# A change to a kernel

A Trainium2 kernel in raw Bass. Each change is traced through the code before it is run; then its result is given, and at the end why.

## The inputs

The reference program's inputs, by name, type and shape:

~~~text
x: float32 [6250, 256]
src: int32 [200000]
dst: int32 [200000]
edge_weight: float32 [200000]
L0_gnn_weight: float32 [256, 256]
L0_gnn_bias: float32 [256]
L0_mix_Wq: float32 [256, 256]
L0_mix_bq: float32 [256]
L0_mix_Wk: float32 [256, 256]
L0_mix_bk: float32 [256]
L0_mix_Wv: float32 [256, 256]
L0_mix_bv: float32 [256]
L0_mix_Wo: float32 [256, 256]
L0_mix_bo: float32 [256]
L0_mix_W1: float32 [256, 1024]
L0_mix_b1: float32 [1024]
L0_mix_W2: float32 [1024, 256]
L0_mix_b2: float32 [256]
L0_mix_ln1_g: float32 [256]
L0_mix_ln1_b: float32 [256]
L0_mix_ln2_g: float32 [256]
L0_mix_ln2_b: float32 [256]
L0_ffn_gamma: float32 [256]
L0_ffn_beta: float32 [256]
L0_ffn_Wr: float32 [256, 8]
L0_ffn_br: float32 [8]
L0_ffn_W1: float32 [8, 256, 512]
L0_ffn_b1: float32 [8, 512]
L0_ffn_W2: float32 [8, 512, 256]
L0_ffn_b2: float32 [8, 256]
~~~

## The kernel

This version passes the check below. Parts that the changes do not touch are left out, as marked.

~~~python
import concourse.bass as bass
from concourse import mybir
from contextlib import ExitStack
F32 = mybir.dt.float32
BF16 = mybir.dt.bfloat16
F16 = mybir.dt.float16
F32R = mybir.dt.float32r
I32 = mybir.dt.int32
I16 = mybir.dt.int16
U32 = mybir.dt.uint32
ALU = mybir.AluOpType
ACT = mybir.ActivationFunctionType
AX = mybir.AxisListType.X
ds = bass.ds
P = 128
N = 6250
NE = 200000
# ... lines 18 to 36 left out
STREAMS = 2
# ... lines 38 to 46 left out
NF = 4
RECW = NF
# ... lines 49 to 57 left out
ROOM = STREAMS * (RUN - 1)
HALF = 8
UNITS = HALF // 2
NG = (NE + NB * (ROOM + P - 1)) // P
STEPS_G = -(-NG // HALF)
NG = STEPS_G * HALF
ROWS = 4
HOTS = 3
AHEAD_HOT = HOTS - 1
AHEAD_LOW = AHEAD_HOT + 1
WIN = 8
NWIN = -(-STEPS_G // WIN)
NPART = 4
WT = WIN * HALF
FIRST = 2 * HALF
NSLOT = NG * P
assert NG % NPART == 0 and NG // NPART <= 512
ZERO_DMAS = 14
assert NSLOT * RECW % (P * ZERO_DMAS) == 0
ZW0 = NSLOT * RECW // (P * ZERO_DMAS)
DUMP = 2048
# ... lines 79 to 115 left out
def wait(eng, sem, value, passed=None):
# ... lines 117 to 121 left out
    def __init__(self, eng, sem, passed=None):
        self.eng, self.sem, self.base, self.off, self.k, self.passed = eng, sem, 0, 0, 0, passed
# ... lines 124 to 159 left out
def program(nc, x, src, dst, edge_weight, gnn_w, gnn_b, Wq, bq, Wk, bk, Wv, bv, Wo, bo,
            W1, b1, W2, b2, ln1_g, ln1_b, ln2_g, ln2_b, gamma, beta, Wr, br, eW1, eb1, eW2, eb2, out):
    support = nc.dram_tensor("support", (NB * P, D), F32).ap()
    slots = nc.dram_tensor("slots", (NSLOT + STREAMS * DUMP, RECW), BF16).ap()
# ... lines 164 to 167 left out
    with ctx:
        def sem(name):
            return ctx.enter_context(nc.semaphore(name))
        def alloc(stack, name, shape, dt=F32):
            return stack.enter_context(nc.sbuf_tensor(name, shape, dt))
        ident = alloc(ctx, "ident", [P, P])
# ... lines 174 to 177 left out
        ps = [ctx.enter_context(nc.psum_tensor(f"ps{i}", [P, 512], F32)) for i in range(8)]
        early = ExitStack()
# ... lines 180 to 210 left out
        before = alloc(sorting, "before", [P, DUP, DUP, CH], BF16)
        fresh = alloc(sorting, "fresh", [P, CH, NB + 1])
        k16 = alloc(sorting, "k16", [P, 2])
        zeros = alloc(sorting, "zeros", [P, ZEROS], BF16)
# ... lines 215 to 217 left out
        ea = alloc(raw, "ea", [P, ECP])
        eb = alloc(raw, "eb", [P, ECP])
        ec = alloc(raw, "ec", [P, ECP])
        ed = alloc(raw, "ed", [P, ECP])
        ee = alloc(raw, "ee", [P, ECP])
        raw.close()
        marks = alloc(sorting, "marks", [P, JT, MROWS, CH], F16)
        piece = alloc(sorting, "piece", [P, JT, P, CH], BF16)
        spread = alloc(sorting, "spread", [P, JT, RUN, NF, CH], BF16)
        place = alloc(sorting, "place", [P, JT, RUN, CH], BF16)
        same = alloc(sorting, "same", [P, DUP, DUP, CH], BF16)
        rec = [alloc(sorting, f"rec{k}", [P, CH, RUN, RECW], BF16) for k in range(2)]
        onehot = [alloc(sorting, f"onehot{k}", [P, JT, NB, CH], BF16) for k in range(2)]
        st_pos = [alloc(sorting, f"st_pos{k}", [P, CH], I32) for k in range(2)]
        tot = alloc(sorting, "tot", [P, STREAMS, NB])
        gcount = alloc(sorting, "gcount", [P, NB])
        gint = alloc(sorting, "gint", [P, NB], I32)
        runs = alloc(sorting, "runs", [P, STREAMS, NB + 1])
        runs_i = alloc(sorting, "runs_i", [P, 3, STREAMS, NB + 1], I32)
        runs_h = alloc(sorting, "runs_h", [P, 2, STREAMS, NB + 1], F16)
        nrun = alloc(sorting, "nrun", [P, CH, NB + 1], F32)
        first = alloc(sorting, "first", [P, CH, NB + 1])
        shift = alloc(sorting, "shift", [P, CH, NB + 1])
        reach = alloc(sorting, "reach", [P, CH, NB + 1])
        top_shift = [alloc(sorting, f"top_shift{k}", [P, CH]) for k in range(2)]
        rank = alloc(sorting, "rank", [P, NB, CH], F16)
        pos = alloc(sorting, "pos", [P, BATCH])
        low_b = alloc(sorting, "low_b", [P, BATCH], BF16)
        high_b = alloc(sorting, "high_b", [P, BATCH], BF16)
        xin = alloc(sorting, "xin", [P, GB, D])
        xn1 = alloc(sorting, "xn1", [P, GB, D])
        xnT1 = alloc(sorting, "xnT1", [P, KC, GB * P])
        shift1 = alloc(sorting, "shift1", [P, GB])
        total = alloc(sorting, "total", [P, 2, GB])
        less_mean = alloc(sorting, "less_mean", [P, GB])
        sup_sb = alloc(sorting, "sup_sb", [P, GB, D])
        tally = alloc(sorting, "tally", [P, NQ * CH, NB], F16)
        flags = alloc(sorting, "flags", [P, KEPT, JT * NB * CH], BF16)
# ... lines 256 to 262 stand in the diff
        t_w = [alloc(early, f"t_w{a}", [P, WT]) for a in range(2)]
        rows = [alloc(early, f"rows{h}", [P, HALF, D]) for h in range(ROWS)]
        hot = [alloc(early, f"hot{h}", [P, HALF, P]) for h in range(HOTS)]
        is_low = [alloc(early, f"is_low{h}", [P, P, HALF], BF16) for h in range(2)]
        iota_x = alloc(early, "iota_x", [P, P, HALF], BF16)
        nought = alloc(early, "nought", [P, 2 * (P + 4)])
        apart = alloc(early, "apart", [P, 432 - E * HC])
        xa = alloc(early, "xa", [P, GB, D])
        xf = alloc(early, "xf", [P, GB, D])
        xn = alloc(early, "xn", [P, GB, D])
        xb2 = alloc(early, "xb2", [P, GB, D])
        xnT = alloc(early, "xnT", [P, KC, GB * P])
        qneg = alloc(early, "qneg", [P, KC, GB * P])
        qphi = alloc(early, "qphi", [P, KC, GB * P])
        attnT = xnT
        tmp = qneg[:, :, :].rearrange("p c n -> p (c n)").rearrange("p (t d) -> p t d", d=D)
        fin = alloc(early, "fin", [P, GB, D])
        h1 = alloc(early, "h1", [P, GB, D])
        hT = xnT
        uT = alloc(early, "uT", [P, FC, GB * P])
        iota_g = uT[:, 0:4, :].rearrange("p a n -> p (a n)")[:, 0:NG]
        gflags = uT[:, 4:8, :].rearrange("p a n -> p (a n)")[:, 0:NG]
        kraw, kneg, krelu, kphi = tmp[:, 0:2, :], tmp[:, 2:4, :], fin[:, 0:2, :], fin[:, 2:4, :]
        vaug = h1[:, :, :].rearrange("p t d -> p (t d)")[:, 0:2 * KC * (P + 4)].rearrange("p (a c e) -> p a c e", a=2, c=KC)
        R = alloc(early, "R", [P, NB + 1, D])
        early.close()
        late = ExitStack()
        work = alloc(late, "work", [P, 5, GB * D])
        lrow_b = alloc(late, "lrow_b", [P, 2, D])
        router_f = alloc(late, "router_f", [P, KC, E])
        br_b = alloc(late, "br_b", [P, E])
        tri_l = alloc(late, "tri_l", [P, P])
        tok_all = alloc(late, "tok_all", [P, NB], I32)
        part_col = alloc(late, "part_col", [P, 1])
        first_row = alloc(late, "first_row", [P, E])
        empty = alloc(late, "empty", [P, 2, ZW])
        zx = [alloc(late, f"zx{r}", [P, GB, ZW]) for r in range(ZB)]
        zT = alloc(late, "zT", [P, KC, GB * P])
        lstats = alloc(late, "lstats", [P, GB, 6])
# ... lines 302 to 311 left out
        run = alloc(late, "run", [P, GB + 1, E])
# ... lines 313 to 315 left out
        pos_r = [alloc(late, f"pos_r{r}", [P, TOPK, GB], I32) for r in range(ZB)]
        tail_f = alloc(late, "tail_f", [P, E])
        tail_i = alloc(late, "tail_i", [P, E], I32)
        filled_i = alloc(late, "filled_i", [P, E], I32)
        tiles_i = alloc(late, "tiles_i", [P, E], I32)
# ... lines 321 to 328 left out
        expert_i = alloc(late, "expert_i", [P, TURNS], I32)
        row_i = alloc(late, "row_i", [P, TURNS], I32)
# ... lines 331 to 357 left out
        z_ready = sem("z_ready")
# ... lines 359 to 386 left out
        sup_stored = sem("sup_stored")
# ... lines 388 to 395 left out
        conv_done = sem("conv_done")
# ... lines 397 to 403 left out
        carried = sem("carried")
        r_zero = sem("r_zero")
# ... lines 406 to 420 left out
        trh_done = sem("trh_done")
        trhc_done = sem("trhc_done")
        ff1_done = sem("ff1_done")
        relu_done = sem("relu_done")
        ff2_done = sem("ff2_done")
        fin_read = sem("fin_read")
        var2_done = sem("var2_done")
        std2_done = sem("std2_done")
        mix_done = sem("mix_done")
        resid_stored = sem("resid_stored")
        late_in = sem("late_in")
        v_done = sem("v_done")
        var_t = sem("var_t")
        std_t = sem("std_t")
        z_done = sem("z_done")
        zt_done = sem("zt_done")
        ztc_done = sem("ztc_done")
        logit_done = sem("logit_done")
        gap_done = sem("gap_done")
        exp_done = sem("exp_done")
        mask_done = sem("mask_done")
        rank_done = sem("rank_done")
        place_done = sem("place_done")
        const_l = sem("const_l")
        bias_in = sem("bias_in")
        cols_in = sem("cols_in")
        weights_in = sem("weights_in")
        picked = sem("picked")
        ztt_done = sem("ztt_done")
        w1_done = sem("w1_done")
        empty_in = sem("empty_in")
        tail_done = sem("tail_done")
        tail_sent = sem("tail_sent")
        map_done = sem("map_done")
        tz_done = sem("tz_done")
        up_done = sem("up_done")
        gelu_done = sem("gelu_done")
        down_done = sem("down_done")
# ... lines 459 to 466 stand in the diff
        v_stored = [sem(f"v_stored{k}") for k in range(3)]
        z_sent = [sem(f"z_sent{k}") for k in range(ZB)]
        zt_in = [sem(f"zt_in{k}") for k in range(RING)]
        MIXW_DMAS = 18
        LATE_DMAS = 4
        SCAT_ALL = NQ * CH // STREAMS * 16
        STORES = 16 * (FULL + 1)
        EARLY = (3, 4, 6, 7)
        LATER = (5, 0, 1, 2)
        def flagged(q, k, kept):
            if kept:
                return flags[:, ds(q, 1), :].rearrange("p a (j b c) -> p (a j) b c", b=NB, c=CH)
            return onehot[k][:, :, :, :]
        def converted(s):
            return 1 if s * HALF < FIRST else s // WIN + 2
        def blocks(g):
            return GB if g < FULL else 1
        def stores_before(g, k):
            return 16 * len(range(k, g + 1, 3))
        def sends_before(g, k):
            return sum(16 * TOPK * blocks(n) for n in range(k, g + 1, ZB))
        def needed(k):
            return k + LEAD - 2 if k < STEPS else FULL
        block = ctx.enter_context(nc.Block())
        @block.sync
        def _(sp):
            split = P * EDGE_COLS
            sp.wait_ge(e_ready, 1)
            for buf, a, done in ((eb[:, :].bitcast(I32), src, src_in), (ea[:, :].bitcast(I32), dst, edges_in),
                                 (ec[:, :], edge_weight, edges_in)):
                sp.dma_start(buf[:, 0:EDGE_COLS], a[0:split].rearrange("(p j) -> p j", p=P)).then_inc(done, 16)
                with nc.allow_non_contiguous_dma(reason="the edges left over, one a partition"):
                    sp.dma_start(buf[0:TAILE, EDGE_COLS:EDGE_COLS + 1], a[split:NE].rearrange("(p j) -> p j", j=1)).then_inc(done, 16)
            def load_x(to, g, nb, done):
                if nb == GB:
                    sp.dma_start(to[:, :, :], x[ds(g * (GB * P), GB * P), :].rearrange("(t p) d -> p t d", p=P)).then_inc(done, 16)
                else:
                    sp.dma_start(to[0:LASTN, 0, :], x[FULL * GB * P:N, :]).then_inc(done, 16)
            load_x(xin, 0, GB, x_in)
            for w, a in ((wg_sb[:, :, :], gnn_w), (wkv_sb[:, :, 0:D], Wk), (wkv_sb[:, :, D:2 * D], Wv),
                         (wq_sb[:, :, :], Wq), (wo_sb[:, :, :], Wo), (w1_sb[:, :, :], W1), (w2_sb[:, :, :], W2)):
                sp.dma_start(w, a.rearrange("(c p) n -> p c n", p=P)).then_inc(mixw_in, 16)
            for n, a in enumerate((bo, b2, ln1_g, ln1_b, ln2_g, ln2_b, gnn_b)):
                sp.dma_start(row_b[:, n, :], a.partition_broadcast(P)).then_inc(mixw_in, 16)
            sp.dma_start(bkv_b[:, 0:D], bk.partition_broadcast(P)).then_inc(mixw_in, 16)
            sp.dma_start(bkv_b[:, D:2 * D], bv.partition_broadcast(P)).then_inc(mixw_in, 16)
            with nc.allow_non_contiguous_dma(reason="bias columns, a few kilobytes"):
                sp.dma_start(bq_col[:, :], bq.rearrange("(c p) -> p c", p=P)).then_inc(mixw_in, 16)
                sp.dma_start(b1_col[:, :], b1.rearrange("(c p) -> p c", p=P)).then_inc(mixw_in, 16)
            with sp.Fori(1, FULL) as g:
                sp.wait_ge(xn_done, g)
                load_x(xin, g, GB, x_in)
            sp.wait_ge(xn_done, FULL)
            load_x(xin, FULL, 1, x_in)
            sp.wait_ge(op_done, KEPT)
            sp.wait_ge(oh_read, NQ + KEPT)
            sp.wait_ge(z_ready, 1)
            sp.dma_start(R[:, :, :].rearrange("p a d -> p (a d)").bitcast(BF16).rearrange("p (a w) -> p a w", w=ZEROS),
                         zeros[:, None, :].to_broadcast([P, (NB + 1) * D * 2 // ZEROS, ZEROS])).then_inc(r_zero, 16)
# ... lines 526 to 539 stand in the diff
            load_x(xf, 0, GB, xf_in)
            with nc.allow_non_contiguous_dma(reason="bias columns, a few kilobytes"):
                for e in range(E):
                    sp.dma_start(b1_cols[:, e, :], eb1[e, :].rearrange("(f p) -> p f", p=P)).then_inc(cols_in, 16)
            def load_rows(to, a, g, done):
                row = g * (GB * P)
                sp.dma_start(to[:, 0:blocks(g), :], a[row:row + blocks(g) * P, :].rearrange("(t p) d -> p t d", p=P)).then_inc(done, 16)
            def load_expert(e):
                for n, (w, chunks) in enumerate(((eW1, KC), (eW2, HC))):
                    sp.dma_start(w_all[:, e, n, :].rearrange("p (c n) -> p c n", c=chunks),
                                 w[e, :, :].rearrange("(c p) n -> p c n", p=P)).then_inc(weights_in, 16)
            def first_tail_loads():
                sp.wait_ge(ff2_done, FULL + 1)
                sp.wait_ge(xnb_stored, STORES)
                sp.wait_ge(resid_stored, 16 * FULL)
                for g in range(3):
                    if g < 2:
                        load_rows(xb[g], xnb, g, xb_in[g])
                    load_rows(y[g], resid, g, y_in[g])
                for k, a in enumerate((gamma, beta)):
                    sp.dma_start(lrow_b[:, k, :], a.partition_broadcast(P)).then_inc(late_in, 16)
                sp.dma_start(br_b[:, :], br.partition_broadcast(P)).then_inc(late_in, 16)
                sp.dma_start(router_f[:, :, :], Wr.rearrange("(c p) n -> p c n", p=P)).then_inc(late_in, 16)
                for e in EARLY:
                    load_expert(e)
            def store_resid(g):
                row = g * (GB * P)
                sp.wait_ge(mix_done, g + 1)
                sp.dma_start(resid[row:row + blocks(g) * P, :].rearrange("(t p) d -> p t d", p=P),
                             fin[:, 0:blocks(g), :]).then_inc(resid_stored, 16)
            for s in range(STEPS_G + 2):
                for b in kv_at(s):
                    g = b // GB + 1
                    if b % GB == 0 and g <= FULL:
                        sp.wait_ge(kxn_done, g)
                        load_x(xa, g, blocks(g), xa_in)
                    if b % GB == 0 and g == FULL + 1:
                        sp.wait_ge(kxn_done, g)
                        load_x(xa, 0, GB, xa_in)
                if s % WIN == 2 and s // WIN + 2 < NWIN:
                    load_slots(s // WIN + 2)
# ... lines 581 to 613 left out
            sp.wait_ge(carried, NG)
# ... lines 615 to 650 left out
        def _(pool):
# ... lines 652 to 658 left out
            pool.iota(blank[:, :, :].rearrange("p t c -> p (t c)").bitcast(I16).rearrange("p (t c) -> p t c", c=RECW)[:, :, RECW - 1],
                      [[1, ZW0 // RECW]], base=0, channel_multiplier=0).then_inc(z_ready, 1)
# ... lines 661 to 671 left out
            pool.affine_select(out=ident[:, :], in_=ones[:, :], compare_op=ALU.is_equal, fill=0.0, base=0,
# ... lines 673 to 681 left out
            for s in range(STREAMS):
                pool.memset(runs[:, s, NB:NB + 1], float(NSLOT + s * DUMP))
# ... lines 684 to 689 left out
            def scatter(q, k):
                wait_apart(pool, idx_done, q + 1, pool_passed)
                for c in range(CH):
# ... lines 693 to 697 left out
                    pool.indirect_dma_start(
                        out=slots, out_offset=bass.IndirectOffsetOnAxis(ap=st_pos[k][0:KP, c:c + 1], axis=0),
# ... lines 700 to 708 left out
            pool.iota(iota_x[:, :, :], [[1, P], [0, HALF]], base=0, channel_multiplier=0, allow_small_or_imprecise_dtypes=True)
            pool.iota(iota_g, [[1, NG]], base=0, channel_multiplier=0, allow_small_or_imprecise_dtypes=True).then_inc(iota_done, 1)
            for s in range(STEPS_G):
                a, h = s // WIN % 2, s % ROWS
                if s % WIN == 0 or s * HALF == FIRST:
                    pool.wait_ge(dst_done, converted(s))
                for j in range(HALF):
                    if j % 2 == 0 and s >= ROWS:
                        pool.wait_ge(summed, (s - ROWS) * UNITS + j // 2 + 1)
                    col = s % WIN * HALF + j
# ... lines 719 to 725 left out
            for t in range(2):
                pool.iota(empty[:, t, TOK:TOK + 1].bitcast(I32), [[0, 1]], base=NB * P + t, channel_multiplier=2)
# ... lines 728 to 745 left out
            def add_pair(i):
# ... lines 747 to 754 left out
                for t in range(width(i)):
                    pool.indirect_dma_start(
                        out=out, out_offset=bass.IndirectOffsetOnAxis(ap=zt[i % RING][:, t, TOK:TOK + 1].bitcast(I32), axis=0),
# ... lines 758 to 777 left out
        def _(pe):
# ... lines 779 to 804 left out
            pe.matmul(ps[6][0:NB, 0:1], lhsT=gspan[:, 0, :], rhs=ident[:, 0:1], start=True, stop=True).then_inc(gcol_done, 1)
            def transposes(nb, source, banks, done):
                for c in range(KC):
                    for j in range(nb):
                        last = pe.transpose(ps[banks[c]][:, j * P:(j + 1) * P], source[:, j, c * P:(c + 1) * P], ident[:, :])
# ... lines 810 to 843 left out
                    half, o = c // (CH // 2), c % (CH // 2) * (RUN * NF)
                    if o == 0 and not (isinstance(q, int) and q == 0):
                        pe.wait_ge(rec_done, q * 2 + (half - 1))
                    for j in range(JT):
                        last = pe.matmul(ps[2 + half][:, o:o + RUN * NF], lhsT=piece[:, j, :, c], rhs=spread[:, j, :, :, c],
                                         start=(j == 0), stop=(j == JT - 1))
                    if c % (CH // 2) == CH // 2 - 1:
                        last.then_inc(sorted_, 1)
            def products(i, j):
                if j == 0:
                    pe.wait_ge(trc_done, i + 1)
                if j >= 2 or not (isinstance(i, int) and i == 0):
                    pe.wait_ge(sup_read, i * GB + (j - 1))
                for c in range(KC):
                    last = pe.matmul(ps[5 + j % 2][:, 0:D], lhsT=xnT1[:, c, j * P:(j + 1) * P], rhs=wg_sb[:, c, :],
                                     start=(c == 0), stop=(c == KC - 1))
                last.then_inc(sup_done, 1)
            def turn(i, nb):
                pe.wait_ge(xn_done, i + 1)
                if not (isinstance(i, int) and i == 0):
                    pe.wait_ge(trc_done, i)
                transposes(nb, xn1, (4, 7), tr_done)
            def pair(i, nb, nxt, kept):
                ranks(i * 2 + 1, 1, kept >= 1)
                if nb > 1:
                    products(i, 1)
                    products(i, 2)
                    products(i, 3)
                sort(i * 2, 0)
                if nb or nxt:
                    ranks(i * 2 + 2, 0, kept == 2)
                if nxt:
                    turn(i + 1, nxt)
                sort(i * 2 + 1, 1, (0,))
                if nxt:
                    products(i + 1, 0)
                sort(i * 2 + 1, 1, (1,))
            pe.wait_ge(mixw_in, 16 * MIXW_DMAS)
            ranks(0, 0, True)
# ... lines 883 to 888 stand in the diff
                last = pe.matmul(ps[k][:, 0:w], lhsT=ones[0:NB, :], rhs=gflags[0:NB, k * w:(k + 1) * w], start=True, stop=True)
# ... lines 890 to 899 stand in the diff
                        last = pe.matmul(ps[q][:, t * D:(t + 1) * D], lhsT=hot[o][:, q * 2 + t, :], rhs=rows[h][:, q * 2 + t, :],
                                         start=True, stop=True)
                    last.then_inc(summed, 1)
            def turn_keys(g):
                pe.wait_ge(kxn_done, g + 1)
                if g:
                    pe.wait_ge(ktrc_done, g)
                transposes(blocks(g), xn, (4, 5), ktr_done)
            def key_value(b):
                g, j = b // GB, b % GB
                pe.wait_ge(ktrc_done, g + 1)
                if b:
                    pe.wait_ge(kraw_done, b)
                    pe.wait_ge(v_read, b)
                for c in range(KC):
                    last = pe.matmul(ps[6][:, :], lhsT=xnT[:, c, j * P:(j + 1) * P], rhs=wkv_sb[:, c, :],
                                     start=(c == 0), stop=(c == KC - 1))
                last.then_inc(kv_done, 1)
            def accumulate(b):
                n = P if b < NB - 1 else LASTN
                pe.wait_ge(kphi_done, b + 1)
                for c in range(KC):
                    last = pe.matmul(ps[7][:, c * (P + 4):c * (P + 4) + P + 1], lhsT=kphi[0:n, b % 2, c * P:(c + 1) * P],
                                     rhs=vaug[0:n, b % 2, c, 0:P + 1], start=False, stop=False, skip_group_check=True)
                last.then_inc(acc_done, 1)
            def query(n, nb):
                T = nb * P
                pe.wait_ge(trc2_done, n + 1)
                for hh in range(KC):
                    for c in range(KC):
                        last = pe.matmul(ps[4 + hh][:, 0:T], lhsT=wq_sb[:, c, hh * P:(hh + 1) * P], rhs=xnT[:, c, 0:T],
                                         start=(c == 0), stop=(c == KC - 1))
                last.then_inc(q_done, 1)
            def attention(n, nb, prev):
                T = nb * P
                pe.wait_ge(qphi_done, n + 1)
                if n == 0:
                    pe.wait_ge(kvbd_done, 1)
                if prev:
                    pe.wait_ge(fin_read, n)
                for hh in range(KC):
                    pe.matmul(ps[6 + hh][:, 0:T], lhsT=kvbd[:, hh, :], rhs=qphi[:, hh, 0:T], start=True, stop=True)
                    last = pe.matmul(ps[4 + hh][:, 0:T], lhsT=ksel[:, hh, :], rhs=qphi[:, hh, 0:T], start=True, stop=True)
                last.then_inc(att_done, 1)
            def projected(n, nb):
                pe.wait_ge(attn_done, n + 1)
                for j in range(nb):
                    for c in range(KC):
                        last = pe.matmul(ps[4 + j // 2][:, (j % 2) * D:(j % 2 + 1) * D], lhsT=attnT[:, c, j * P:(j + 1) * P],
                                         rhs=wo_sb[:, c, :], start=(c == 0), stop=(c == KC - 1))
                last.then_inc(wo_done, 1)
            def hidden(n, nb, chunks):
                T = nb * P
                if 0 in chunks:
                    pe.wait_ge(trhc_done, n + 1)
                for f in chunks:
                    if f >= 2:
                        pe.wait_ge(relu_done, n * FC + (f - 1))
                    for c in range(KC):
                        last = pe.matmul(ps[4 + f % 2][:, 0:T], lhsT=w1_sb[:, c, f * P:(f + 1) * P], rhs=hT[:, c, 0:T],
                                         start=(c == 0), stop=(c == KC - 1))
                    last.then_inc(ff1_done, 1)
            def contracted(n, j, nb):
                if j == 0:
                    pe.wait_ge(relu_done, n * FC + FC)
                for f in range(FC):
                    last = pe.matmul(ps[6 + j // 2][:, (j % 2) * D:(j % 2 + 1) * D], lhsT=uT[:, f, j * P:(j + 1) * P],
                                     rhs=w2_sb[:, f, :], start=(f == 0), stop=(f == FC - 1))
                if j == nb - 1:
# ... lines 969 to 974 stand in the diff
                    key_value(b)
                    if b % GB == GB - 1:
                        turn_keys(b // GB + 1)
                    if b:
                        accumulate(b - 1)
                if s == KV_LAST + 1:
                    accumulate(NB - 1)
                    pe.matmul(ps[7][:, 0:2 * (P + 4)], lhsT=ones[:, :], rhs=nought[:, 0:2 * (P + 4)],
                              start=False, stop=True).then_inc(kvacc_done, 1)
                for g in range(FULL + 1):
                    l, nb = local(g, s), blocks(g)
                    if l == 9 or l == 10:
                        hidden(g, nb, range((l - 9) * 4, (l - 8) * 4))
                    if l == 11:
                        for j in range(min(2, nb)):
                            contracted(g, j, nb)
                    if l == 12:
                        for j in range(2, nb):
                            contracted(g, j, nb)
                    if l == -1:
                        pe.wait_ge(xn2_done, g + 1)
                        if g:
                            pe.wait_ge(relu_done, g * FC)
                        else:
                            pe.wait_ge(ktrc_done, FULL + 1)
                        transposes(nb, xn, (4, 5), tr2_done)
                    if l == 0:
                        query(g, nb)
                    if l == 2:
                        attention(g, nb, g)
                    if l == 5:
                        projected(g, nb)
                    if l == 8:
                        pe.wait_ge(h1_done, g + 1)
                        transposes(nb, h1, (6, 7), trh_done)
            def turned(g, nb):
                pe.wait_ge(z_done, g + 1)
                for c in range(KC):
                    for j in range(nb):
                        last = pe.transpose(ps[4 + c][:, j * P:(j + 1) * P], zx[g % ZB][:, j, c * P:(c + 1) * P], ident[:, :])
# ... lines 1015 to 1041 left out
            def tz(i):
                pe.wait_ge(zt_in[i % RING], 16 * (i // RING + 1))
                pe.wait_ge(ztt_done, i)
                for c in range(KC):
                    for t in range(width(i)):
                        last = pe.transpose(ps[0][:, c * PT + t * P:c * PT + (t + 1) * P], zt[i % RING][:, t, c * P:(c + 1) * P], ident[:, :])
# ... lines 1048 to 1093 left out
        def _(act):
            act.wait_ge(z_ready, 2)
            for k in range(ZERO_DMAS):
                act.dma_start(slots[0:NSLOT, :].rearrange("(p a t) c -> a p (t c)", p=P, a=ZERO_DMAS)[k, :, :],
                              blank[:, :, :].rearrange("p t c -> p (t c)")).then_inc(slots_zero, 16)
            def split_fields(f):
# ... lines 1100 to 1102 left out
                else:
                    number = (eb, ea)[f - 2][:, :].bitcast(I32).rearrange("p (n c) -> p n c", c=CH)
# ... lines 1105 to 1203 left out
            def weigh_edges(s):
                a, h, o = s // WIN % 2, s % 2, s % HOTS
                act.wait_ge(is_low_done, s + 1)
                act.wait_ge(conv_done, converted(s))
                if s >= HOTS:
                    act.wait_ge(summed, (s - HOTS + 1) * UNITS)
                for k in range(HALF):
                    col = s % WIN * HALF + k
# ... lines 1212 to 1322 left out
        def _(dve):
            seq = Chain(dve, dve_seq, dve_passed)
            srci, dsti, shifted = [e[:, :].bitcast(I32) for e in (eb, ea, ed)]
# ... lines 1326 to 1341 left out
            weight, bits = ec[:, :].bitcast(I32), ee[:, :].bitcast(I32)
# ... lines 1343 to 1432 left out
                    last = dve.bn_stats(out=stats[:, j, :], in_=source[:, j, :])
                seq(last, apart=True)
                for j in range(nb):
                    last = dve.bn_aggr(out=m[:, j, :], in_=stats[:, j, :])
                last.then_inc(done, 1)
            def normalise(i, nb):
                dve.wait_ge(std_done, i + 1)
                seq(dve.reciprocal(out=frs[:, 0:nb], in_=frs[:, 0:nb]))
                dve.tensor_copy(out=mv[:, ds(i * GB, nb), 0], in_=fmv[:, 0:nb, 0])
                dve.tensor_copy(out=rstd[:, ds(i * GB, nb)], in_=frs[:, 0:nb])
                dve.scalar_tensor_tensor(out=shift1[:, 0:nb], in0=fmv[:, 0:nb, 0], scalar=-1.0, in1=frs[:, 0:nb],
                                         op0=ALU.mult, op1=ALU.mult).then_inc(scale_done, 1)
            def pair(i, nb, nxt, kept):
                if not kept:
                    flag(i * 2 + 1, 1, i * 2 + (NQ + 1))
                locate(i * 2, 0)
                position(i * 2, 0, kept)
                spread_out(i * 2, 0)
                if (nb or nxt) and kept < 2:
                    flag(i * 2 + 2, 0, i * 2 + (NQ + 2))
                locate(i * 2 + 1, 1)
                if nxt:
                    normalise(i + 1, nxt)
                position(i * 2 + 1, 1, kept)
                spread_out(i * 2 + 1, 1)
            dve.wait_ge(mixw_in, 16 * MIXW_DMAS)
            normalise(0, GB)
            dve.wait_ge(tallied, NQ)
            over_sort(dve, seq, SORT_SEQ, pair)
            def close_keys():
                dve.wait_ge(kvacc_done, 1)
                for c in range(KC):
                    o = c * (P + 4)
                    seq(dve.tensor_copy(out=ksum[:, c:c + 1], in_=ps[7][:, o + P:o + P + 1]))
                    seq(dve.scalar_tensor_tensor(out=kvbd[:, c, :], in0=bkv_b[:, D + c * P:D + (c + 1) * P], scalar=ksum[:, c:c + 1],
                                                 in1=ps[7][:, o:o + P], op0=ALU.mult, op1=ALU.add))
                    dve.tensor_tensor(out=kvbd[:, c, :], in0=kvbd[:, c, :], in1=blockones[:, :], op=ALU.mult)
                for c in range(KC):
                    last = dve.tensor_scalar(out=ksel[:, c, :], in0=blockones[:, :], scalar1=ksum[:, c:c + 1], scalar2=None, op0=ALU.mult)
# ... lines 1472 to 1487 stand in the diff
                                  op1=ALU.bitwise_and).then_inc(dst_done, 1)
                dve.tensor_scalar(out=bits[0], in0=word, scalar1=P - 1, scalar2=None, op0=ALU.bitwise_and)
                dve.tensor_scalar(out=bits[1], in0=word, scalar1=6, scalar2=0x6000, op0=ALU.logical_shift_left, op1=ALU.bitwise_and)
                dve.tensor_scalar(out=bits[2], in0=word, scalar1=9, scalar2=29, op0=ALU.logical_shift_right, op1=ALU.logical_shift_left)
                seq(dve.tensor_scalar(out=weight, in0=w_word, scalar1=LOW_BITS, scalar2=None, op0=ALU.bitwise_and))
                dve.tensor_copy(out=t_low[a][:, lo:n], in_=bits[0])
                seq(dve.tensor_tensor(out=weight, in0=weight, in1=bits[1], op=ALU.bitwise_or))
                seq(dve.tensor_tensor(out=weight, in0=weight, in1=bits[2], op=ALU.bitwise_or))
                dve.sem_inc(conv_done, 1)
            def select(s):
                a, h = s // WIN % 2, s % 2
                if s >= 2:
                    dve.wait_ge(hot_done, s - 1)
                col = s % WIN * HALF
                dve.tensor_tensor(out=is_low[h][:, :, :], in0=iota_x[:, :, :],
                                  in1=t_low[a][:, None, col:col + HALF].to_broadcast([P, P, HALF]), op=ALU.is_equal).then_inc(is_low_done, 1)
            def carry_on(s):
                _, where = nc.values_load_multi_w_load_instructions(
                    dest_i[0:1, s * HALF:(s + 1) * HALF], [mybir.EngineType.DVE], min_val=0, max_val=NB,
                    skip_runtime_bounds_check_because="a sum over NB rows of flags that are 0 or 1")
                for q in range(UNITS):
                    for t in range(2):
                        g = s * HALF + q * 2 + t
                        there = R[:, ds(where[q * 2 + t], 1), :].rearrange("p a d -> p (a d)")
                        if g:
                            dve.wait_ge(carried, g)
                        if t == 0:
                            dve.wait_ge(summed, s * UNITS + q + 1)
                        dve.tensor_tensor(out=there, in0=there, in1=ps[q][:, t * D:(t + 1) * D], op=ALU.add).then_inc(carried, 1)
            def widen_keys(g):
                dve.wait_ge(xa_in, g * 16 + 16)
                if g:
                    dve.wait_ge(ktr_done, g)
                for j in range(blocks(g)):
                    b = g * GB + j
                    last = dve.tensor_scalar(out=xn[:, j, :], in0=xa[:, j, :], scalar1=mv[:, b, 0:1], scalar2=rstd[:, b:b + 1],
                                             op0=ALU.subtract, op1=ALU.mult)
                last.then_inc(kxn_done, 1)
# ... lines 1526 to 1555 left out
                seq(last)
                for hh in range(KC):
                    dve.wait_ge(qexp_done, n * KC + (hh + 1))
                    last = dve.tensor_tensor(out=qphi[:, hh, 0:T], in0=qphi[:, hh, 0:T], in1=qneg[:, hh, 0:T], op=ALU.add)
                last.then_inc(qphi_done, 1)
            def weigh_heads(n, nb, step):
                T = nb * P
                if step == 0:
                    dve.wait_ge(att_done, n + 1)
                    for hh in range(KC):
                        last = dve.tensor_scalar(out=attnT[:, hh, 0:T], in0=ps[4 + hh][:, 0:T], scalar1=1e-6, scalar2=None, op0=ALU.add)
                    seq(last)
                    dve.reciprocal(out=attnT[:, 0, 0:T], in_=attnT[:, 0, 0:T])
                else:
                    seq(dve.reciprocal(out=attnT[:, 1, 0:T], in_=attnT[:, 1, 0:T]))
                    for hh in range(KC):
                        last = dve.tensor_tensor(out=attnT[:, hh, 0:T], in0=ps[6 + hh][:, 0:T], in1=attnT[:, hh, 0:T], op=ALU.mult)
                    last.then_inc(attn_done, 1)
            def add_halves(nb, to, base, banks):
                for q in range(-(-nb // 2)):
                    w = min(2, nb - 2 * q)
                    last = dve.tensor_tensor(out=to[:, 2 * q:2 * q + w, :], in0=base[:, 2 * q:2 * q + w, :],
                                             in1=ps[banks + q][:, 0:w * D].rearrange("p (t d) -> p t d", d=D), op=ALU.add)
                return last
            def layer_norm(n, nb, t, m, r, std_ready, rows_gb, to):
                dve.wait_ge(std_ready, n + 1)
                seq(dve.reciprocal(out=r[:, 0:nb], in_=r[:, 0:nb]))
                for j in range(nb):
                    last = dve.scalar_tensor_tensor(out=t[:, j, :], in0=t[:, j, :], scalar=m[:, j, 0:1], in1=row_b[:, rows_gb[0], :],
                                                    op0=ALU.subtract, op1=ALU.mult)
                seq(last)
                for j in range(nb):
                    last = dve.scalar_tensor_tensor(out=to[:, j, :], in0=t[:, j, :], scalar=r[:, j:j + 1], in1=row_b[:, rows_gb[1], :],
                                                    op0=ALU.mult, op1=ALU.add)
                return last
            def finish(g, nb):
                seq(layer_norm(g, nb, fin, fmv, frs, std2_done, (4, 5), fin))
                dve.wait_ge(xf_in, g * 16 + 16)
                dve.tensor_tensor(out=fin[:, 0:nb, :], in0=fin[:, 0:nb, :], in1=xf[:, 0:nb, :], op=ALU.add).then_inc(mix_done, 1)
# ... lines 1595 to 1600 stand in the diff
            select(1)
            convert(0, FIRST)
            dve.tensor_scalar(out=gflags[0:NB, :], in0=iota_g[0:NB, :], scalar1=gcol[0:NB, 0:1],
                              scalar2=None, op0=ALU.is_ge).then_inc(flags_done, 1)
            dve.memset(vaug[:, :, :, P:P + 1], 1.0)
            widen_keys(0)
            dve.wait_ge(flags_summed, 1)
            for k in range(NPART):
                w = NG // NPART
                last = dve.tensor_copy(out=dest_i[:, k * w:(k + 1) * w], in_=ps[k][:, 0:w])
            last.then_inc(dest_done, 1)
            dve.wait_ge(dest_done, 1)
            dve.wait_ge(r_zero, 16)
            select(2)
# ... lines 1615 to 1622 stand in the diff
                    if b % GB == 0 and b // GB < FULL:
                        widen_keys(b // GB + 1)
                    phi(b)
                if s == KV_LAST + 1:
                    close_keys()
                for g in range(FULL + 1):
                    l, nb = local(g, s), blocks(g)
                    if l == 13:
                        dve.wait_ge(ff2_done, g + 1)
                        if g:
                            dve.wait_ge(resid_stored, g * 16)
                        add_halves(nb, fin, h1, 6).then_inc(fin_read, 1)
                    if l == 14:
                        dve.wait_ge(fin_read, g + 1)
                        moments(fin, nb, fmv, var2_done)
                    if l == (17 if g < FULL else 16):
                        finish(g, nb)
                    if l == -2:
                        widen(g, nb)
                    if l == 1:
                        queries(g, nb)
                    if l in (3, 4):
                        weigh_heads(g, nb, l - 3)
                    if l == 5:
                        seq(dve.tensor_tensor(out=xn[:, 0:nb, :], in0=xn[:, 0:nb, :], in1=wide(0, nb), op=ALU.add))
                    if l == 6:
                        dve.wait_ge(wo_done, g + 1)
                        seq(add_halves(nb, tmp, xn, 4))
                        moments(tmp, nb, gmv, var1_done)
                    if l == 7:
                        layer_norm(g, nb, tmp, gmv, grs, std1_done, (2, 3), h1).then_inc(h1_done, 1)
                    if l == 9:
                        dve.wait_ge(trh_done, g + 1)
                        dve.tensor_tensor(out=h1[:, 0:nb, :], in0=h1[:, 0:nb, :], in1=wide(1, nb), op=ALU.add)
            def read(g):
                k, nb = g % 3, blocks(g)
                dve.wait_ge(xb_in[g % 2], 16 * (g // 2 + 1))
                dve.wait_ge(y_in[k], 16 * (g // 3 + 1))
                base = xb[g % 2]
# ... lines 1662 to 1711 left out
            def weigh_shares(n):
# ... lines 1713 to 1722 left out
                dve.tensor_copy(out=z[:, 0:nb, TOK].bitcast(I32), in_=tok_all[:, n * GB:n * GB + nb])
# ... lines 1724 to 1881 left out
~~~

## The check

Each version is built for the chip and then run in the instruction-level simulator with its race detector on. The run must end, and the outputs must be finite and agree with the reference within bounds. A version can fail by a data race, a semaphore race, a deadlock, NaN or inf, wrong values, a read of memory that it has not written, or a refusal by the build. The simulator fills memory that was never written with NaN and refuses most reads of bytes that still belong to an earlier tile.

## Change 1, to the kernel above

~~~diff
--- before.py
+++ after.py
@@ -256,7 +256,9 @@
         blank = alloc(sorting, "blank", [P, ZW0 // RECW, RECW], BF16)
         sorting.close()
         dest_i = alloc(early, "dest_i", [P, NG], I32)
-        raws = [alloc(early, f"raws{a}", [P, WT, RECW], BF16) for a in range(2)]
+        lines = alloc(early, "lines", [P, P, RECW], BF16)
+        raws = alloc(early, "raws", [P, WT, RECW], BF16)
+        ident_b = alloc(early, "ident_b", [P, WT], BF16)
         t_bits = alloc(early, "t_bits", [P, 3, WT], I32)
         t_dst = [alloc(early, f"t_dst{a}", [P, WT], I32) for a in range(2)]
         t_low = [alloc(early, f"t_low{a}", [P, WT], BF16) for a in range(2)]
@@ -459,8 +461,10 @@
         y_done = sem("y_done")
         y_added = sem("y_added")
         scattered = [sem(f"scattered{k}") for k in range(2)]
-        first_in = sem("first_in")
-        raw_in = [sem(f"raw_in{k}") for k in range(2)]
+        lines_in = sem("lines_in")
+        lines_turned = sem("lines_turned")
+        raw_copied = sem("raw_copied")
+        ident_b_done = sem("ident_b_done")
         gathered = [[sem(f"gathered{h}{q}") for q in range(UNITS)] for h in range(ROWS)]
         xb_in = [sem(f"xb_in{k}") for k in range(2)]
         y_in = [sem(f"y_in{k}") for k in range(3)]
@@ -526,14 +530,12 @@
             for s in range(STREAMS):
                 sp.wait_ge(scattered[s], SCAT_ALL)
             sp.wait_ge(sup_stored, STORES)
-            table = slots[0:NSLOT, :].rearrange("(g p) c -> p g c", p=P)
+            table = slots[0:NSLOT, :].rearrange("(g p) c -> g p c", p=P)
             def load_slots(w):
                 n = min(WT, NG - w * WT)
-                if w >= 2:
-                    sp.wait_ge(conv_done, w)
-                lo = FIRST if w == 0 else 0
-                sp.dma_start(raws[w % 2][:, lo:n, :], table[:, w * WT + lo:w * WT + n, :]).then_inc(raw_in[w % 2], 16)
-            sp.dma_start(raws[0][:, 0:FIRST, :], table[:, 0:FIRST, :]).then_inc(first_in, 16)
+                if w:
+                    sp.wait_ge(lines_turned, w)
+                sp.dma_start(lines[0:n, :, :], table[w * WT:w * WT + n, :, :]).then_inc(lines_in, 16)
             load_slots(0)
             load_x(xa, 0, GB, xa_in)
             load_slots(1)
@@ -883,6 +885,14 @@
             turn(0, GB)
             products(0, 0)
             over_sort(pe, None, 0, pair)
+            def turn_lines(w, bank):
+                n = min(WT, NG - w * WT)
+                pe.wait_ge(lines_in, w * 16 + 16)
+                for f in range(RECW):
+                    last = pe.matmul(bank[:, f * WT:f * WT + n], lhsT=lines[0:n, :, f], rhs=ident_b[0:n, 0:n], start=True, stop=True)
+                last.then_inc(lines_turned, 1)
+            pe.wait_ge(ident_b_done, 1)
+            turn_lines(0, ps[6])
             pe.wait_ge(flags_done, 1)
             for k in range(NPART):
                 w = NG // NPART
@@ -890,10 +900,16 @@
             last.then_inc(flags_summed, 1)
             pe.wait_ge(dest_done, 1)
             def sum_half(s):
-                h, o = s % ROWS, s % HOTS
+                h, o, w = s % ROWS, s % HOTS, s // WIN + 1
+                turning = s % WIN == 1 and w < NWIN
+                if turning:
+                    pe.wait_ge(carried, s * HALF)
+                    turn_lines(w, ps[UNITS - 1])
                 pe.wait_ge(hot_done, s + 1)
                 for q in range(UNITS):
                     pe.wait_ge(gathered[h][q], (s // ROWS + 1) * 32)
+                    if turning and q == UNITS - 1:
+                        pe.wait_ge(raw_copied, w + 1)
                     if s:
                         pe.wait_ge(carried, (s - 1) * HALF + (q + 1) * 2)
                     for t in range(2):
@@ -969,6 +985,7 @@
                     last.then_inc(ff2_done, 1)
             pe.matmul(ps[7][:, 0:2 * (P + 4)], lhsT=ones[:, :], rhs=nought[:, 0:2 * (P + 4)], start=True, stop=False)
             turn_keys(0)
+            pe.wait_ge(raw_copied, 1)
             for s in range(STEPS_G):
                 sum_half(s)
                 for b in kv_at(s):
@@ -1472,16 +1489,19 @@
                 last.then_inc(kvbd_done, 1)
             def wide(row, nb):
                 return row_b[:, row:row + 1, :].to_broadcast([P, nb, D])
+            def take_lines(w, bank):
+                n = min(WT, NG - w * WT)
+                dve.wait_ge(lines_turned, w + 1)
+                if w:
+                    dve.wait_ge(conv_done, w + 1)
+                dve.tensor_copy(out=raws[:, 0:n, :], in_=bank[:, 0:RECW * WT].rearrange("p (c t) -> p t c", c=RECW)[:, 0:n, :]).then_inc(raw_copied, 1)
             def convert(w, lo=0, hi=WT):
                 a, n = w % 2, min(hi, NG - w * WT)
-                words = raws[a][:, :, :].rearrange("p t c -> p (t c)").bitcast(I32).rearrange("p (t c) -> p t c", c=2)
+                words = raws[:, :, :].rearrange("p t c -> p (t c)").bitcast(I32).rearrange("p (t c) -> p t c", c=2)
                 w_word, word = words[:, lo:n, 0], words[:, lo:n, 1]
                 bits = [t_bits[:, k, lo:n] for k in range(3)]
                 weight = t_w[a][:, lo:n].bitcast(I32)
-                if w == 0 and lo == 0:
-                    dve.wait_ge(first_in, 16)
-                else:
-                    dve.wait_ge(raw_in[a], w // 2 * 16 + 16)
+                dve.wait_ge(raw_copied, w + 1)
                 if w >= 2:
                     dve.wait_ge(hot_done, (w - 1) * WIN)
                 dve.tensor_scalar(out=t_dst[a][:, lo:n], in0=word, scalar1=16, scalar2=0x1FFF, op0=ALU.logical_shift_right,
@@ -1595,6 +1615,8 @@
             for s in range(STREAMS):
                 dve.wait_ge(scattered[s], SCAT_ALL)
             dve.wait_ge(sup_stored, STORES)
+            dve.tensor_copy(out=ident_b[:, :], in_=ident[:, 0:WT]).then_inc(ident_b_done, 1)
+            take_lines(0, ps[6])
             convert(0, 0, FIRST)
             dve.wait_ge(iota_done, 1)
             select(0)
@@ -1615,8 +1637,11 @@
             for s in range(STEPS_G):
                 if s + AHEAD_LOW < STEPS_G:
                     select(s + AHEAD_LOW)
+                turning = s % WIN == 1 and s // WIN + 1 < NWIN
+                if turning:
+                    take_lines(s // WIN + 1, ps[UNITS - 1])
                 carry_on(s)
-                if s % WIN == 1 and s // WIN + 1 < NWIN:
+                if turning:
                     convert(s // WIN + 1)
                 for b in kv_at(s):
                     keys(b)
~~~

### Trace

1. Hunks in order.
   - Allocations: `raws` goes from two buffers to one [P, 64, 4] BF16 (512 bytes). `lines` [P, 128, 4] BF16 (1024 bytes) and `ident_b` [P, 64] BF16 (128 bytes) are new. Later `early` tensors move up.
   - Semaphores: `first_in` and `raw_in` go; `lines_in`, `lines_turned`, `raw_copied` and `ident_b_done` come.
   - Sync: `table` becomes line-major, and `load_slots` fills `lines`.
   - TensorE: `turn_lines` into ps[6] for window 0 and into ps[3] inside `sum_half`; new waits on `raw_copied`.
   - VectorE: `take_lines`, `convert` on one `raws`, the copy into `ident_b`, and `turning` before `carry_on`.

2. Shapes. `lines[0:n, :, :]` takes `table[w*WT : w*WT+n]`, so partition g holds slot line g, 128 records of 4 fields, 1024 contiguous bytes. The matmul `lhsT=lines[0:n, :, f], rhs=ident_b[0:n, 0:n]` has K=n, M=128, N=n and gives bank[p, f*64+g] = lines[g, p, f]. With n=64 that is 256 fp32 columns, inside a 512-column bank. `take_lines` views 256 columns as (c t) and writes raws[p, t, c], the old layout. A short last window reads only columns t<n, the ones written. Operands are SBUF bf16 into fp32 PSUM, and VectorE may read PSUM and write bf16 to SBUF. All legal.

3. Do bit-packed fields survive a matmul? A NaN or inf pattern in one line would poison its neighbours through 0*NaN. The sort already multiplies the same four fields: `rhs=spread[:, j, :, :, c]` with NF=4=RECW, in bf16. `convert` rebuilds bits 13, 14 and 29 to 31 of the weight from `word`, which fits fields kept out of the all-ones exponent. The lines that build `rec` are left out. A product with 1.0 plus zeros is exact in fp32, and so is the copy back to bf16.
   Padding slots come from `blank`: three zero fields and a count from `pool.iota(blank...)` in the last, about NG/14 values, tiny as bf16. If such a value became 0, the index in `t_dst` would be 0, in range, with weight word zero, so nothing is added. All of slots[0:NSLOT] is written by the zeroing DMAs. No NaN arises here.

4. `ident_b`: `dve.tensor_copy(out=ident_b[:, :], in_=ident[:, 0:WT]).then_inc(ident_b_done, 1)`, and TensorE waits `ident_b_done` 1 before its first use. Rows 0 to n-1 of the first n columns are an identity. Closed.

5. ps[6] at window 0. Earlier users include `products` with odd j, whose result must be read first. `turn_lines(0, ps[6])` follows `lines_in` 16, issued after `sp.wait_ge(sup_stored, STORES)`, and `ident_b_done`, which VectorE raises after the same wait. The stores follow the reads of those banks. The next user is `key_value`, inside the step loop after `pe.wait_ge(raw_copied, 1)`. `turn_keys(0)` between uses 4 and 5, and the `nought` matmul uses 7. No collision.

6. ps[3] in a middle trip, s=9, w=2. TensorE waits `carried` 72, so every VectorE add from steps 0 to 8 has finished reading ps[3]. Four matmuls write columns 0 to 255 and the last raises `lines_turned` to 3. VectorE waits 3, copies, and raises `raw_copied` to 3. TensorE runs q=0,1,2, and at q=3 waits `raw_copied` 3 before writing ps[3]. Each start flag clears bits, not data, as the Trainium skill's PSUM page states, so the four column groups, each finished by its own matmul, do not spoil each other. First trip s=1, w=1: `carried` 8, `lines_turned` 2, `raw_copied` 2. The last turning step has the same form with n possibly short.

7. Does reuse of the one `raws` race? `take_lines(1)` waits `conv_done` 2. Window 0 raises it twice (`convert(0, 0, FIRST)` and `convert(0, FIRST)`), window w brings it to w+2, so waiting w+1 means window w-1 is finished. The `sem_inc` follows `seq` calls; the body of `Chain` is left out, but all reads of `raws` precede two chained writes of `weight`. The following read waits `raw_copied` w+1, which covers VectorE's same-engine read-after-write that the Trainium skill's VectorE page says the automatic DRAIN after every op does not make safe.

8. `lines` reuse and its semaphore. `load_slots(w)` waits `lines_turned` w for w>0. Matmuls complete in program order, so the last one's increment covers all four reads. Only one load is in flight, so `lines_in` 16(w+1) cannot be met by a mix of two DMAs, the hazard the DMA page warns of. Closed.

9. Can the engines wait in a ring? Start: VectorE raises `ident_b_done`, then waits `lines_turned` 1; TensorE needs only that and `lines_in`; then `flags_done` and `flags_summed` follow in the old order. Sync issues window 0, `xa`, then waits `lines_turned` 1 for window 1; none of these needs anything later from Sync.
   Step 1: VectorE does `select(4)`, needing `hot_done` 3, meaning weights for steps 0 to 2, with no `summed` wait since HOTS is 3. Then `take_lines(1)` needs TensorE at the head of step 1, which needs `carried` 8 from VectorE's step 0. Sync at s=2 waits `lines_turned` 2, from TensorE step 1.
   Step 9: `select(12)` needs `hot_done` 11, so weights for step 10, which need `summed` 32 (steps 0 to 7) and `conv_done` 3, from step 1. Window 2 was loaded at Sync's s=2. TensorE's tail of step 8 was already required by `carry_on(9)`. No ring in the printed lines; some Sync lines in the loop are left out.

10. Placement. Growth is 1024+512+128-1024 = 640 bytes per partition. `lines` takes exactly the old `raws` bytes, loaded at the same point. `raws` and `ident_b` are first written by VectorE after `scattered` and `sup_stored`, so the sort is over.
   Everything from `t_bits` to `R` moves 640 bytes up. `R` is zeroed before the sort ends; its lower edge moves away from live buffers, and its upper edge may reach farther over `flags` or `blank`. `op_done` and `oh_read` are waited; the ordering of `blank`'s last read rests on left-out lines.
   At the other end, `first_tail_loads` fills `late` buffers while the last `fin` and `xf` are live, after `resid_stored` 16*FULL. Only block 0 of each, 1024 bytes, is then in use, so a small move is likely to stay clear, but the `w_all` allocation is left out. `apart`, sized `432 - E * HC`, is not adjusted. The total cannot be formed, because persistent tensors are left out.

11. Weighing. Dataflow, counts, banks and operands all agree. The riskiest new access is the write of ps[3] by `turn_lines` between sums, closed by `pe.wait_ge(carried, s * HALF)` before and `pe.wait_ge(raw_copied, w + 1)` after. What remains is the unseen effect of the 640-byte move: first an overlap race between `early` and its neighbours, then lack of space. The forecast is a pass.

Verdict before the run: it passes the check (chance of passing: 71 in 100).

### Result

The version failed with a data race.

~~~text
RaceCondition: Single-core race (core 0)
WRITE(lines) without proper synchronization with prior op READ(zeros) that updates r_zero to 16, but this WRITE only waited on r_zero >= 0. Both are SDMA packets (numbered per (queue, engine) ring, over the whole run, in the order their producers registered them): prior is packets on HWDGE queue of SP (qSPDynamicHW) engines 0,1,2,3,4,5,6,7,8,9,10,11,12,13,14,15 (#37 on engine 0); current is packets on HWDGE queue of SP (qSPDynamicHW) engines 0,1,2,3,4,5,6,7,8,9,10,11,12,13,14,15 (#38 on engine 0): the two DMAs spray these bytes over their engines differently (or the simulator does not know whi [cut]
Prior Instruction I-98 :  SP DMACopy wait:S[z_ready]>=1 out=[dt.bfloat16@R_set:[[25600, 128], [400, 64], [1, 400]]] in=[dt.bfloat16@zeros_set:[[400, 128], [0, 64], [1, 400]]] queue=qSPDynamicHW mode=Copy oob_is_err=True cce_op=AluOpType.bypass single_packet=False ant_dge_precooked=False  update:S[r_zero]+=16
Current Instruction I-102 :  SP DMACopy wait:S[sup_stored]>=208 out=[dt.bfloat16@lines_set:[[512, 64], [1, 512]]] in=[dt.bfloat16@slots_set:[[512, 64], [1, 512]]] queue=qSPDynamicHW mode=Copy oob_is_err=True cce_op=AluOpType.bypass single_packet=False ant_dge_precooked=False  update:S[lines_in]+=16
~~~

## Trying a fix

I-98, the DMA that clears `R`, may still read `zeros` when I-102, the first load into `lines`, writes the same bytes; Sync waited for `r_zero` 0, not 16. The old `raws` loads ran over 128 partitions, as the read does, so likely each byte stayed on one ring, where a later write follows an earlier read. `sp.dma_start(lines[0:n, :, :], ...)` has 64 partitions, hence another spray, and nothing orders engines. The message is cut there. A repair is to make Sync see `r_zero` 16 before `load_slots(0)`; one wait covers every later load. The same slip may touch `ident_b`: it starts 1536 bytes past `lines`, `zeros` is 800 bytes long, and VectorE writes it without that count. A wait there closes it whatever the left-out offsets are.

~~~diff
--- before.py
+++ after.py
@@ -531,4 +531,5 @@
                 sp.wait_ge(scattered[s], SCAT_ALL)
             sp.wait_ge(sup_stored, STORES)
+            sp.wait_ge(r_zero, 16)
             table = slots[0:NSLOT, :].rearrange("(g p) c -> g p c", p=P)
             def load_slots(w):
@@ -1616,4 +1617,5 @@
                 dve.wait_ge(scattered[s], SCAT_ALL)
             dve.wait_ge(sup_stored, STORES)
+            dve.wait_ge(r_zero, 16)
             dve.tensor_copy(out=ident_b[:, :], in_=ident[:, 0:WT]).then_inc(ident_b_done, 1)
             take_lines(0, ps[6])
~~~

The full count of 16 means that all of I-98 has finished, its reads of `zeros` included, before `lines` or `ident_b` is written. I-98 was issued earlier on Sync and depends on nothing after the new waits, so no ring of waits arises; VectorE already waited for this count later. The build got through placement. What remains is a second overlap from the 640-byte move, or a fault in a later window, which the first race hid. Chance of passing: 70 in 100.

The patched version passed the check.

The run confirms the Sync wait together with the VectorE wait; the patched version was not run on a chip. The Sync wait cures the fault. The VectorE wait guesses at left-out offsets and adds order that no message asked for. Given up is the overlap of the clearing of `R` with the first `lines` load and the `ident_b` copy. A wait under `w == 0` in `load_slots` would serve too.

## Why change 1 failed

The Trainium skill's DMA page gives the deciding rule: within one queue of one engine, a later descriptor's completion shows that an earlier one has finished reading; nothing orders the 16 engines. Before the change, likely only equal spraying kept the slot loads behind the clearing's reads. By that page a chip has no order here either; slot records could reach `R` in place of zeros. No run measured how likely that timing is.

The trace in hindsight. Step 10 drew a wrong conclusion from "`lines` takes exactly the old `raws` bytes, loaded at the same point." The byte range per partition is indeed the same, but it was taken as equal safety, while the rearrangement went from `"(g p) c -> p g c"` to `"(g p) c -> g p c"`.

The same step assumed "`R` is zeroed before the sort ends". The code only issues that DMA before the `scattered` waits; no printed Sync line between it and `load_slots(0)` waits for its end. The step never considered the source of that transfer, which may still be in flight, though `zeros` is in `sorting` and `lines` in `early`, which reuse memory. The exact overlap needs left-out allocations, but the missing wait and the new partition count are printed. The step's reason for `raws` and `ident_b`, that the sort is over after `scattered` and `sup_stored`, has the same gap in its argument: those waits do not cover that read. No run shows that either tensor met it.

Step 8 checked `lines` against its own reuse, not against the buffer that held the bytes before. Step 11 looked to the 640-byte move, but by step 10's own account `lines` did not move.

To carry over. When a DMA writes memory that an earlier DMA may still read, look for a wait that covers the full count of the earlier DMA's semaphore. Without one, the order may rest only on both accesses to a byte running on the same ring, and a change of shape, such as the partition count here, or of queue can take that order away.
